# A change to a kernel

A Trainium2 kernel in raw Bass. Each change is traced through the code before it is run; then its result is given, and at the end why.

## The inputs

The reference program's inputs, by name, type and shape:

~~~text
x: float32 [8, 256, 128]
ctx_1024: float32 [8, 64, 128]
mask_SxS2_if1: int32 [256, 64]
mask_BxS2_bk0: bool [8, 64]
L0_xattn_w_sim: float32 [384]
L0_xattn_b_sim: float32 [1]
L0_xattn_W_qv: float32 [512, 128]
L0_xattn_b_qv: float32 [128]
L0_ffn_gate_w: float32 [128, 8]
L0_ffn_gate_b: float32 [8]
L0_ffn_w1: float32 [8, 128, 512]
L0_ffn_b1: float32 [8, 512]
L0_ffn_w2: float32 [8, 512, 128]
L0_ffn_b2: float32 [8, 128]
L1_xattn_Wq: float32 [128, 128]
L1_xattn_bq: float32 [128]
L1_xattn_Wk: float32 [128, 128]
L1_xattn_bk: float32 [128]
L1_xattn_Wv: float32 [128, 128]
L1_xattn_bv: float32 [128]
L1_xattn_Wo: float32 [128, 128]
L1_xattn_bo: float32 [128]
L1_ffn_bn_gamma: float32 [128]
L1_ffn_bn_beta: float32 [128]
L1_ffn_w_q: float32 [2048, 128]
L1_ffn_keys_p: float32 [8, 32, 2, 128]
L1_ffn_down: float32 [8192, 128]
L1_ffn_up: float32 [8192, 128]
L2_xattn_q_w: float32 [128, 128]
L2_xattn_q_b: float32 [128]
L2_xattn_kv_w: float32 [128, 256]
L2_xattn_kv_b: float32 [256]
L2_xattn_proj_w: float32 [128, 128]
L2_xattn_proj_b: float32 [128]
L2_ffn_router_w0: float32 [128, 32]
L2_ffn_wg0: float32 [32, 128, 64]
L2_ffn_wu0: float32 [32, 128, 64]
L2_ffn_wd0: float32 [32, 64, 128]
L2_ffn_router_w1: float32 [128, 32]
L2_ffn_wg1: float32 [32, 128, 64]
L2_ffn_wu1: float32 [32, 128, 64]
L2_ffn_wd1: float32 [32, 64, 128]
L3_xattn_Wq: float32 [128, 1024]
L3_xattn_bq: float32 [1024]
L3_xattn_Wk: float32 [128, 1024]
L3_xattn_bk: float32 [1024]
L3_xattn_Wv: float32 [128, 1024]
L3_xattn_bv: float32 [1024]
L3_xattn_Wo: float32 [1024, 128]
L3_xattn_bo: float32 [128]
L3_xattn_ln_gamma: float32 [128]
L3_xattn_ln_beta: float32 [128]
L3_ffn_gate_w: float32 [64, 128]
L3_ffn_gate_bias: float32 [64]
L3_ffn_We_gate: float32 [64, 128, 64]
L3_ffn_We_up: float32 [64, 128, 64]
L3_ffn_We_down: float32 [64, 64, 128]
L3_ffn_Ws_gate: float32 [128, 64]
L3_ffn_Ws_up: float32 [128, 64]
L3_ffn_Ws_down: float32 [64, 128]
~~~

## The kernel

This version passes the check below. Parts that the changes do not touch are left out, as marked.

~~~python
from contextlib import ExitStack
import concourse.bass as bass
from concourse import mybir
F32 = mybir.dt.float32
F32R = mybir.dt.float32r
BF16 = mybir.dt.bfloat16
I32 = mybir.dt.int32
U32 = mybir.dt.uint32
U8 = mybir.dt.uint8
ALU = mybir.AluOpType
ACT = mybir.ActivationFunctionType
AX = mybir.AxisListType
P = 128
D = 128
B, S, C = 8, 256, 64
T = B * S
NT = T // P
BLK = 512
NB = T // BLK
TPB = BLK // P
H = 16
HC = H * C
# ... lines 23 to 26 left out
E2, E3, FH = 32, 64, 64
# ... lines 28 to 31 left out
class Tally:
    def __init__(self, eng, sem):
        self.eng, self.sem, self.n = eng, sem, 0
    def mark(self, ins):
        ins.then_inc(self.sem, 1)
        self.n = self.n + 1
        return ins
    def wait(self):
        self.eng.wait_ge(self.sem, self.n)
    def settle(self, ins):
        self.mark(ins)
        self.wait()
    def enter(self, i, per):
        self.base, self.per = self.n, per
        self.n = self.base + i * per
    def leave(self, times):
# ... lines 48 to 59 stand in the diff
    with eng.Fori(1, NB - 1) as i:
        for r in range(TPB):
            step(i * TPB + r, r, i)
    for n in range(NT - TPB, NT):
        step(n, n % TPB, NB - 1)
COLS = {}
ROWS = {}
def _place(table, names):
    at = 0
# ... lines 69 to 76 left out
class Core:
    def __init__(self, nc, ctx, dram):
        self.nc, self.ctx, self.dram = nc, ctx, dram
        self.own_sems, self.last_sems = [], []
        self.offset = {}
        def sb(name, shape, dt=F32):
            self.offset[name] = nc.sbuf_base
            return ctx.enter_context(nc.sbuf_tensor(name, shape, dt))
        self.X = sb("X", [P, NT, D])
        self.XN = sb("XN", [P, NT, D])
        self.XT = sb("XT", [P, T])
        self.RA = sb("RA", [P, 12288])
        self.RB = sb("RB", [P, 16384])
        self.RC = sb("RC", [P, 8448])
        self.RW = sb("RW", [P, 4096])
        self.identf = sb("identf", [P, P])
# ... lines 93 to 99 stand in the diff
        self.before = sb("before", [P, G3 * G3])
        self.gates = sb("gates", [P, 2 * E2 + E3])
        self.eps = sb("eps", [P, 1])
        self.cols = sb("cols", [P, NCOLS])
        self.rows = sb("rows", [P, NROWS])
        self.ctxT = sb("ctxT", [P, B * C])
        self.stats = sb("stats", [P, NT, 6])
        self.mom = sb("mom", [P, 8, NT])
        self.region = {"RA": self.RA, "RB": self.RB, "RC": self.RC, "RD": self.RD}
        self.PS = ctx.enter_context(nc.psum_tensor("PS", [P, 8, BLK], F32))
        self.PB = self.PS[:].bitcast(BF16)
    def rounded(self, name, region, at, width, partitions=P):
        return self.nc.alloc_sbuf_tensor_at(name, [partitions, width], F32R, offset=self.offset[region] + 4 * at)[:]
    def sem(self, name):
        self.own_sems.append(self.nc.alloc_semaphore(name=name))
        return self.own_sems[-1]
    def lasting_sem(self, name):
        return self.ctx.enter_context(self.nc.semaphore(name))
    def clear_last(self, pool):
        if self.last_sems:
            self.nc.clear_and_free_semaphores(self.last_sems)
        self.last_sems, self.own_sems = self.own_sems, []
    def col(self, name, k=0):
        at, _ = COLS[name]
        return self.cols[:, at + k:at + k + 1]
    def row(self, name):
        at, width = ROWS[name]
        return self.rows[:, at:at + width]
def over(ap, axis, n):
    ap = ap.unsqueeze(axis)
    shape = list(ap.shape)
    shape[axis] = n
    return ap.broadcast_to(shape)
class Norm:
    def __init__(self, k, name, src, turn=True, counted=False):
        self.k, self.src, self.turn = k, src, turn
        self.counted = counted
        self.var_ready = k.sem(f"{name}_var_ready")
        self.std_ready = k.sem(f"{name}_std_ready")
        self.xn_ready = k.sem(f"{name}_xn_ready")
        self.xt_turned = k.sem(f"{name}_xt_turned")
        self.xt_ready = k.sem(f"{name}_xt_ready")
def count_tile(dve, k, src, t, added, n, paced):
    dve.wait_ge(added, n)
    if paced is not None and not isinstance(n, int):
        dve.sem_inc(paced, 1)
    return dve.bn_stats(k.stats[:, t, :], src[:, t, :])
def norm_vector(dve, k, nm, own, loaded=None, between=None):
    st, mom = k.stats, k.mom
# ... lines 149 to 168 left out
def norm_scalar(act, k, nm, first=None, high=None):
# ... lines 170 to 181 left out
    def __init__(self, k, name, src, region, at, counted=False):
        super().__init__(k, name, src, counted=counted)
        self.XH, self.XL = k.rounded(f"{name}_x_high", region, at, T), k.rounded(f"{name}_x_rest", "XN", 0, T)
        self.xh_ready, self.xl_ready = k.sem(f"{name}_xh_ready"), k.sem(f"{name}_xl_ready")
# ... lines 186 to 193 left out
def norm_tensor(pe, k, nm, behind=None):
    for t in range(NT):
        pe.wait_ge(nm.xn_ready, t + 1)
        mm = pe.transpose(k.PS[:, t // TPB, bass.ts(t % TPB, P)], k.XN[:, t, :], k.identf[:])
# ... lines 198 to 204 left out
    nc, dram = k.nc, k.dram
    k.made, k.zeroed = k.lasting_sem("constants_made"), k.lasting_sem("zeroed")
# ... lines 207 to 210 left out
    k.att_loaded, k.keys_loaded = k.lasting_sem("att_loaded"), k.lasting_sem("keys_loaded")
    k.l2f_loaded, k.l3x_loaded = k.lasting_sem("l2f_loaded"), k.lasting_sem("l3x_loaded")
    k.l3f_loaded, k.l3d_loaded = k.lasting_sem("l3f_loaded"), k.lasting_sem("l3d_loaded")
# ... lines 214 to 228 left out
        def _(sp):
            xv = dram["x"].rearrange("(t p) d -> p t d", p=P)
            for q in range(NB):
                sp.dma_start(k.X[:, 4 * q:4 * q + 4, :], xv[:, 4 * q:4 * q + 4, :]).then_inc(k.x_loaded[q], 16)
        @block.gpsimd
        def _(pool):
            own = Tally(pool, k.made)
            own.settle(pool.memset(k.identf[:], 0.0))
            own.settle(pool.affine_select(out=k.identf[:], in_=k.identf[:], compare_op=ALU.not_equal, fill=1.0,
                                          base=0, pattern=[[-1, P]], channel_multiplier=1))
def loads(sp, k):
    dram = k.dram
# ... lines 241 to 245 left out
    sp.dma_start(k.ctxK, dram["ctxK"]).then_inc(k.l0x_loaded, 16)
    sp.dma_start(k.Wqv, dram["Wqv"]).then_inc(k.l0x_loaded, 16)
    sp.dma_start(k.W1_0, dram["w1_0"]).then_inc(k.w1_loaded, 16)
    sp.dma_start(k.W2_0, dram["w2_0"]).then_inc(k.l0f_loaded, 16)
    sp.dma_start(k.b2_0, dram["b2_0"]).then_inc(k.l0f_loaded, 16)
    sp.dma_start(k.gw0, dram["gw0"]).then_inc(k.l0f_loaded, 16)
    for n in range(2):
        sp.dma_start(k.Wa[n], dram[f"wa{n + 1}"]).then_inc(k.att_loaded, 16)
    sp.dma_start(k.mask1, dram["mask1"]).then_inc(k.att_loaded, 16)
    sp.dma_start(k.RC[:, 7936:8064].bitcast(I32),
                 dram["mask2"].broadcast_to([P, B * C // 4])).then_inc(k.att_loaded, 16)
    sp.dma_start(k.RC[:, 0:2048], dram["w_q"]).then_inc(k.keys_loaded, 16)
    sp.dma_start(k.RC[:, 2048:2560], dram["keysT"]).then_inc(k.keys_loaded, 16)
    sp.dma_start(k.RC[:, 2560:3584], dram["downT"]).then_inc(k.keys_loaded, 16)
    sp.dma_start(k.RC[:, 3584:4608], dram["up"]).then_inc(k.keys_loaded, 16)
# ... lines 261 to 267 stand in the diff
    dve.tensor_scalar(k.mask1_add, k.mask1, 0, FAR, ALU.is_equal, ALU.mult).then_inc(k.masks_made, 1)
    dve.tensor_scalar(k.mask2_add, k.mask2, 0, FAR, ALU.not_equal, ALU.mult).then_inc(k.masks_made, 1)
def constants(pool, k, own):
    own.settle(pool.iota(k.iota[:], pattern=[[1, E2]], base=0, channel_multiplier=0,
                         allow_small_or_imprecise_dtypes=True))
# ... lines 273 to 279 stand in the diff
                                  base=P // H - 1, pattern=[[P // H, H]], channel_multiplier=-1))
    own.settle(pool.tensor_tensor(k.head8[:], k.head16[:, 0:H // 2], k.head16[:, H // 2:], ALU.add))
# ... lines 282 to 289 stand in the diff
class Pieces:
    def __init__(self, k, name, region, at, pieces, rows=P):
        self.pieces = []
        for n, (width, rest_region, rest_at) in enumerate(pieces):
            self.pieces.append((k.region[region][0:rows, at:at + width],
                                k.rounded(f"{name}_high{n}", region, at, width, rows),
# ... lines 296 to 302 left out
    def pair(self, at, width=P):
        return self.cut(at, width)[1:]
class Split:
    def __init__(self, k, name):
        self.rounded, self.subtracted = k.sem(f"{name}_rounded"), k.sem(f"{name}_subtracted")
        self.ready, self.paced = k.sem(f"{name}_parts_split"), k.sem(f"{name}_paced")
    def round(self, act, span):
        whole, high, rest = span
        act.activation(rest, whole, ACT.Copy).then_inc(self.rounded, 1)
    def subtract(self, pool, n, span):
        whole, high, rest = span
        pool.wait_ge(self.rounded, n + 1)
        pool.sem_inc(self.paced, 1)
        pool.tensor_tensor(rest, whole, rest, ALU.subtract).then_inc(self.subtracted, 1)
    def finish(self, act, n, span):
        whole, high, rest = span
        act.wait_ge(self.subtracted, n + 1)
        act.sem_inc(self.paced, 1)
        act.activation(high, whole, ACT.Copy).then_inc(self.ready, 1)
def keep_busy(pe, k, bank, times):
    for _ in range(times):
        pe.matmul(k.PS[:, bank, 0:P], k.identf[:], k.identf[:], start=True, stop=True)
def similarity_attention(k):
    nc, PS, RB = k.nc, k.PS, k.RB
    nm = Norm(k, "l0x", k.X)
# ... lines 328 to 334 left out
    vec, gps = k.sem("l0x_vector"), k.sem("l0x_gpsimd")
    w_ready, sim_ready = k.sem("l0x_w_ready"), k.sem("l0x_sim_ready")
    max_ready, shifted, exped = k.sem("l0x_max_ready"), k.sem("l0x_shifted"), k.sem("l0x_exped")
# ... lines 338 to 342 left out
    out_done, biased, x_added = k.sem("l0x_out_done"), k.sem("l0x_biased"), k.sem("l0x_x_added")
# ... lines 344 to 360 left out
    SIM, MT, BC, HC = 4, 6, 6, 7
# ... lines 362 to 365 left out
        def _(sp):
            loads(sp, k)
# ... lines 368 to 516 left out
    def __init__(self, gate, up, down, bias=0.0, spread=None, fresh=True):
        self.gate, self.up, self.down, self.bias = gate, up, down, bias
        self.spread, self.fresh = spread, fresh
        self.rows = gate[0].shape[1]
# ... lines 521 to 526 left out
    def __init__(self, k, name, pieces, width, loaded, count):
        super().__init__(k, name)
        self.pieces, self.width, self.loaded, self.count = pieces, width, loaded, count
    def span(self, i, r):
        return tuple(a[:, bass.ts(i, self.width)] for a in self.pieces[r])
class Later(Split):
    def __init__(self, k, name, first, jobs, needs):
        super().__init__(k, name)
        self.first, self.jobs, self.needs = first, jobs, needs
    def need(self, pe, what, c):
        if (what, c) in self.needs:
            pe.wait_ge(self.ready, self.needs[what, c])
class Experts:
    GATE, UP, ACC, TURN = 0, 2, 6, 7
    def __init__(self, k, name, passes, func, nm, ring, later=None):
        self.k, self.passes, self.func = k, passes, func
        self.nm, self.XH, self.XL, self.later = nm, nm.XH, nm.XL, later
        region, at = ring
# ... lines 545 to 556 left out
        self.out_added = k.sem(f"{name}_out_added")
        self.paced, self.paced_count = k.sem(f"{name}_paced"), k.sem(f"{name}_paced_count")
# ... lines 559 to 607 left out
    k, K, PS = e.k, e.K, e.k.PS
    def down(j, c, st):
        pe.wait_ge(e.hidden_ready, j * K + c + 1)
        rows = slice(0, st.rows)
        product3(pe, PS[:, e.ACC, :], st.down, (e.HIGH[c][rows, :], e.REST[c][rows, :]),
                 start=(c == 0 and extra is None), stop=(c == K - 1)).then_inc(e.down_done, 1)
    def turn():
        for r in range(TPB):
            mm = pe.transpose(PS[:, e.TURN, bass.ts(r, P)], e.OT[:, bass.ts(r, P)], k.identf[:])
        mm.then_inc(e.out_turned, 1)
    def block(j, i, g, steps, before):
        first = isinstance(j, int) and j == 0
# ... lines 620 to 660 left out
    PS, K = e.k.PS, e.K
# ... lines 662 to 690 left out
def experts_vector(dve, e, count=True):
    k, PS, K = e.k, e.k.PS, e.K
# ... lines 693 to 731 left out
def experts_sync(sp, e, r, between=None):
# ... lines 733 to 736 left out
    for at, (g, i, c, n) in enumerate(e.spread_steps()):
# ... lines 738 to 742 left out
        first, count = e.passes[g][c].spread
        rows = over(r.kept[first:first + count, bass.ts(i, BLK)], 0, P // count)
# ... lines 745 to 758 left out
class Route:
    LOGITS, TURN = 4, 4
    def __init__(self, k, name, experts, groups):
        self.k, self.E, self.G, self.R = k, experts, groups, NT * groups
        n = NT * groups * experts
        RB = k.RB
        self.rows = lambda at: RB[:, at:at + n].rearrange("p (r e) -> p r e", e=experts)
        self.L, self.W, self.T1, self.T2 = (self.rows(at) for at in (0, 1024, 2048, 3072))
        self.top = RB[:, 5632:5632 + 8 * self.R].rearrange("p (r j) -> p r j", j=8)
        self.at = RB[:, 5888:5888 + 8 * self.R].bitcast(U32).rearrange("p (r j) -> p r j", j=8)
# ... lines 769 to 771 left out
        self.kept = k.nc.dram_tensor(f"{name}_kept", (groups * experts, T), F32, kind="Internal").ap()
        self.kept_ready = [k.sem(f"{name}_kept_ready{q}") for q in range(NB)]
        self.logits_ready = k.sem(f"{name}_logits_ready")
        self.shifted = k.sem(f"{name}_route_shifted")
        self.exped = k.sem(f"{name}_route_exped")
# ... lines 777 to 784 left out
        mm = pe.matmul(r.logits[:, bass.ts(t, w)], k.XT[:, bass.ts(t, P)], gate, start=True, stop=True)
# ... lines 786 to 822 left out
        mm = pe.transpose(k.PS[0:r.G * r.E, r.TURN + t // TPB, bass.ts(t % TPB, P)], w, k.identf[:])
# ... lines 824 to 829 left out
def gelu_experts(k):
    nm, r = SplitNorm(k, "l0f", k.X, "RB", 8320, counted=True), Route(k, "l0f", E0, 1)
# ... lines 832 to 836 left out
    vec = k.sem("l0f_vector")
    def bias2(pe, i):
        pe.matmul(k.PS[:, ex.ACC, :], k.b2_0, r.WT[:, bass.ts(i, BLK)], start=True, stop=False)
    with k.nc.Block() as block:
        @block.sync
        def _(sp):
            experts_sync(sp, ex, r)
        @block.gpsimd
        def _(pool):
            k.clear_last(pool)
            experts_gpsimd(pool, ex)
        @block.vector
        def _(dve):
            own = Tally(dve, vec)
            nm.vector(dve, own)
            route_top2(dve, k, r, own, k.row("gate_b"), renormalise=True)
            experts_vector(dve, ex)
        @block.scalar
        def _(act):
            norm_scalar(act, k, nm, high=nm.high)
            route_exp(act, r)
            act.preload_act_table(ex.func)
            experts_scalar(act, ex, r)
        @block.tensor
        def _(pe):
# ... lines 862 to 1164 stand in the diff
    s = lambda what: k.sem(f"l{n}x_{what}")
    vec, gps, bv_loaded = s("vector"), s("gpsimd"), s("bv_loaded")
    v_ready, v_biased, v_placed, k_ready, k_placed = s("v_ready"), s("v_biased"), s("v_placed"), s("k_ready"), s("k_placed")
    bk_masked, q_ready, q_stored, biased = s("bk_masked"), s("q_ready"), s("q_stored"), s("biased")
    score_ready, shifted, exped, p_turned, p_stored = s("score_ready"), s("shifted"), s("exped"), s("p_turned"), s("p_stored")
    pv_ready, scaled, out_ready, out_added = s("pv_ready"), s("scaled"), s("out_ready"), s("out_added")
    wq, wk, wv, wo = (wa[:, m, :] for m in range(4))
# ... lines 1172 to 1174 left out
    QT = RB[:, 6144:8192]
    SS = [RB[:, 8192 + HC * r:8192 + HC * (r + 1)] for r in range(4)]
    PT = [RB[:, 12288 + HC * r:12288 + HC * (r + 1)] for r in range(2)]
    rec = [RB[:, 14336 + P * r:14336 + P * (r + 1)] for r in range(2)]
    oT = [RB[:, 14592 + P * r:14592 + P * (r + 1)] for r in range(2)]
    Vb = RB[:, 14848:15872].rearrange("p (b t e) -> p b t e", b=B, t=4)
    bv = k.RW[:, 0:D]
    top = [k.RW[:, 128 + H * r:128 + H * (r + 1)] for r in range(2)]
    masked_bk = k.RW[:, 160:160 + H // 2]
    TURN, PV, OUT, KB = 4, 6, 7, 7
    score = [PS[:, 2 * r:2 * r + 2, :].rearrange("p a f -> p (a f)") for r in range(2)]
    turn_ps = PS[:, TURN:TURN + 2, :].rearrange("p a f -> p (a f)")
    v_ps = turn_ps.rearrange("p (b t e) -> p b t e", b=B, t=4)
    heads = lambda a: a.rearrange("p (h c) -> p h c", c=C)
    scale = (D // H) ** -0.5
    with nc.Block() as block:
        @block.sync
        def _(sp):
            sp.dma_start(bv, k.dram[f"bv{n}"].broadcast_to([P, D])).then_inc(bv_loaded, 16)
            if before:
                before(sp)
# ... lines 1196 to 1254 left out
            def store_q(q):
                act.wait_ge(q_ready, q + 1)
                act.activation(QT[:, bass.ts(q, BLK)], PS[:, PV + q % 2, :], ACT.Identity,
                               bias=k.col(f"bq{n}")).then_inc(q_stored, 1)
# ... lines 1259 to 1263 left out
            def exp(t):
                act.wait_ge(shifted, t + 1)
                act.activation(SS[t % 4], SS[t % 4], ACT.Exp, scale=scale).then_inc(exped, 1)
# ... lines 1267 to 1375 left out
def product_keys(k):
    nc, PS, RA, RB, RC = k.nc, k.PS, k.RA, k.RB, k.RC
    nm = Norm(k, "l1f", k.X, counted=True)
    s = lambda what: k.sem(f"l1f_{what}")
    vec, paced = s("vector"), s("paced")
# ... lines 1381 to 1385 left out
    m_ready, out_ready, out_added = s("m_ready"), s("out_ready"), s("out_added")
# ... lines 1387 to 1400 left out
    mv, bstd, brstd, scale, shift, tmp = (k.mom[:, j, 0:2] for j in range(6))
    OUT, SP, Z, WF = 6, 7, 6, 7
# ... lines 1403 to 1441 left out
            def add_out(n):
                dve.wait_ge(out_ready, n + 1)
                dve.tensor_tensor(k.X[:, n, :], k.X[:, n, :], PS[:, OUT, 0:D], ALU.add).then_inc(out_added, 1)
# ... lines 1445 to 1591 left out
    ahead = Ahead(k, "l2f_first", [k.l2f_first.cut(at, n // 4) for at in range(0, n, n // 4)], n // 16,
                  k.l2f_loaded, 96)
    narrow_attention(k, 2, k.Wa[1], k.mask2_add, False, before=load, ahead=ahead)
def silu_experts(k):
    nm, r = SplitNorm(k, "l2f", k.X, "RB", 8320, counted=True), Route(k, "l2f", E2, 2)
# ... lines 1597 to 1612 left out
    vec = k.sem("l2f_vector")
    with k.nc.Block() as block:
# ... lines 1615 to 1624 left out
        def _(pool):
            k.clear_last(pool)
            experts_gpsimd(pool, ex)
# ... lines 1628 to 1634 left out
        def _(act):
# ... lines 1636 to 1640 left out
        def _(pe):
            norm_tensor(pe, k, nm, behind=lambda b: route_logits(pe, k, r, nm, k.gates[:, 0:2 * E2], b))
            experts_tensor(pe, ex, r)
class PostNorm:
    def __init__(self, k):
        self.k, self.nm, self.shifted = k, Norm(k, "l3y", k.XN, turn=False, counted=True), k.sem("l3y_shifted")
    def vector(self, dve, own, out_added):
        k = self.k
        dve.wait_ge(out_added, NT)
        norm_vector(dve, k, self.nm, own)
        dve.wait_ge(self.nm.xn_ready, NT)
        own.settle(dve.tensor_tensor(k.XN[:], k.XN[:], over(k.row("ln_gamma"), 1, NT), ALU.mult))
        dve.wait_ge(self.shifted, 1)
        dve.tensor_tensor(k.X[:], k.X[:], k.XN[:], ALU.add)
    def scalar(self, act):
        norm_scalar(act, self.k, self.nm)
    def gpsimd(self, pool):
# ... lines 1658 to 1685 stand in the diff
    groups = lambda a: full(a).rearrange("p (g e) -> p g e", e=GE)
    four = lambda a: full(a).rearrange("p (t g h) -> p t g h", g=G3, h=G3)
    small = k.RB[:, 8320:8320 + 8 * NT * G3].rearrange("p (n g) -> p n g", n=8)
    total, rank, low = (small[:, n, :] for n in range(3))
    pg = lambda a: a.rearrange("p (t g) -> p t g", g=G3)
    dve.wait_ge(r.exped, 1)
# ... lines 1692 to 1731 left out
    nm, r = SplitNorm(k, "l3f", k.X, "RA", 5376), Route(k, "l3f", E2, 2)
# ... lines 1733 to 1737 left out
    pair = lambda at: k.l3f_first.pair(at) if at < 7168 else tail.pair(at - 7168)
# ... lines 1739 to 1751 left out
    vec = k.sem("l3f_vector")
# ... lines 1753 to 1767 left out
        def _(pool):
            k.clear_last(pool)
            later.subtract(pool, 0, later.first[0])
            experts_gpsimd(pool, ex)
# ... lines 1772 to 1788 left out
        def _(pe):
            norm_tensor(pe, k, nm, behind=lambda b: route_logits(pe, k, r, nm, k.gates[:, 2 * E2:2 * E2 + E3], b))
            experts_tensor(pe, ex, r)
# ... lines 1792 to 1841 left out
    col = lambda z: z.reshape(-1, P).T
# ... lines 1843 to 1858 left out
    dram = {}
    for name, a in arrays.items():
        dram[name] = nc.dram_tensor(f"in_{name}", a.shape, _mybir.dt.from_np(a.dtype), kind="ExternalInput").ap()
# ... lines 1862 to 1865 left out
~~~

## The check

Each version is built for the chip and then run in the instruction-level simulator with its race detector on. The run must end, and the outputs must be finite and agree with the reference within bounds. A version can fail by a data race, a semaphore race, a deadlock, NaN or inf, wrong values, a read of memory that it has not written, or a refusal by the build. The simulator fills memory that was never written with NaN and refuses most reads of bytes that still belong to an earlier tile. The race detector takes semaphore waits and drains, with what follows from them, as order. Queue order serves between TensorE's matmuls and transposes, except in the row-tile case below; on another engine it does not order a compute instruction's write after an earlier compute instruction's read, whatever the distance. It also counts as data races, when nothing orders them, two engines on one PSUM bank and 32-partition quadrant, reads included; two matmuls from different row tiles of one tiling mode into one bank and quadrant; and two Pool instructions in which different Q7 cores both read or both write the same 16 partitions, the cores being counted from each operand's start partition. A wait on an engine's compute instruction covers its earlier compute instructions. Most reads of SBUF or PSUM bytes last written under another tensor's name are refused, padding included.

## Change 1, to the kernel above

~~~diff
--- before.py
+++ after.py
@@ -48,12 +48,6 @@
         self.n = self.base + times * self.per
 def known(n, least):
     return not isinstance(n, int) or n >= least
-def rolled(eng, total, unroll, step):
-    for n in range(unroll):
-        step(n, n)
-    with eng.Fori(1, total // unroll) as i:
-        for r in range(unroll):
-            step(i * unroll + r, r)
 def run_tiles(eng, step):
     for n in range(TPB):
         step(n, n, 0)
@@ -93,7 +87,6 @@
         self.identb = sb("identb", [P, P], BF16)
         self.RD = sb("RD", [P, 3584])
         self.head16 = sb("head16", [P, H])
-        self.head2 = sb("head2", [P, 2])
         self.head8 = sb("head8", [P, H // 2])
         self.vmask = sb("vmask", [P, 2, 32])
         self.iota = sb("iota", [P, E2])
@@ -261,7 +254,6 @@
 def fills(dve, k):
     dve.memset(k.eps[:], EPS).then_inc(k.zeroed, 1)
     dve.memset(k.head16[:], 1.0).then_inc(k.zeroed, 1)
-    dve.memset(k.head2[:], 0.0).then_inc(k.zeroed, 1)
     dve.memset(k.vmask[:], 0.0).then_inc(k.zeroed, 1)
 def additive_masks(dve, k):
     dve.wait_ge(k.att_loaded, 64)
@@ -273,7 +265,7 @@
     own.settle(pool.memset(k.identb[:], 0.0))
     own.settle(pool.affine_select(out=k.identb[:], in_=k.identb[:], compare_op=ALU.not_equal, fill=1.0, base=0,
                                   pattern=[[-1, P]], channel_multiplier=1))
-    pool.wait_ge(k.zeroed, 4)
+    pool.wait_ge(k.zeroed, 3)
     own.settle(pool.affine_select(out=k.head16[:], in_=k.head16[:], compare_op=ALU.is_ge, fill=0.0, base=0,
                                   pattern=[[-(P // H), H]], channel_multiplier=1))
     own.settle(pool.affine_select(out=k.head16[:], in_=k.head16[:], compare_op=ALU.is_ge, fill=0.0,
@@ -282,8 +274,6 @@
     for s in range(2):
         for u in range(2):
             own.settle(pool.memset(k.vmask[64 * s:64 * s + 64, u, 8 * (2 * u + s):8 * (2 * u + s) + 8], 1.0))
-    own.settle(pool.memset(k.head2[0:64, 0:1], 1.0))
-    own.settle(pool.memset(k.head2[64:P, 1:2], 1.0))
     own.settle(pool.memset(k.before[:], 1.0))
     own.settle(pool.affine_select(out=k.before[:], in_=k.before[:], compare_op=ALU.is_gt, fill=0.0, base=0,
                                   pattern=[[1, G3], [-1, G3]], channel_multiplier=0))
@@ -862,303 +852,6 @@
             pe.wait_ge(k.l0f_loaded, 48)
             norm_tensor(pe, k, nm, behind=lambda b: route_logits(pe, k, r, nm, k.gw0, b))
             experts_tensor(pe, ex, r, extra=bias2)
-class Heads:
-    def __init__(self, name, chunks, wq, wk, wv, wo, bq, bk, bv, scale, head_mask, QT, VT,
-                 spare, bk_all, counted, mask=None, per_tile=False, ahead=None):
-        self.counted, self.ahead = counted, ahead
-        self.name, self.chunks, self.spare, self.bk_all = name, chunks, spare, bk_all
-        self.wq, self.wk, self.wv, self.wo = wq, wk, wv, wo
-        self.bq, self.bk, self.bv, self.scale = bq, bk, bv, scale
-        self.head_mask, self.QT, self.VT = head_mask, QT, VT
-        self.mask, self.per_tile = mask, per_tile
-def heads_attention(k, hd, bias_row, weights_loaded, before=None, after=None, late=None):
-    nc, PS = k.nc, k.PS
-    nm = Norm(k, hd.name, k.X, counted=hd.counted)
-    target = k.XN if after else k.X
-    s = lambda what: k.sem(f"{hd.name}_{what}")
-    vec = s("vector")
-    k_ready, v_ready, v_biased, bk_masked = s("k_ready"), s("v_ready"), s("v_biased"), s("bk_masked")
-    k_masked, paced = (s("k_masked_vector"), s("k_masked_scalar")), s("paced")
-    v_spread, vw_ready, vw_stored = s("v_spread"), s("vw_ready"), s("vw_stored")
-    q_ready, q_stored, score_ready, shifted = s("q_ready"), s("q_stored"), s("score_ready"), s("shifted")
-    exped, summed, normed, p_turned, p_stored = s("exped"), s("summed"), s("normed"), s("p_turned"), s("p_stored")
-    out_ready, out_added, biased = s("out_ready"), s("out_added"), s("biased")
-    NC, HPC = hd.chunks, H // hd.chunks
-    Kall = k.RB[:, 0:8192].rearrange("p (b h c) -> p b h c", b=B, h=H)
-    Kflat = k.RB[:, 0:8192].rearrange("p (b n) -> p b n", b=B)
-    VW = k.RB[:, 8192:16384].rearrange("p (b c n) -> p b c n", b=B, n=D)
-    VWflat = k.RB[:, 8192:16384].rearrange("p (b n) -> p b n", b=B)
-    SS = hd.spare + [k.RW[:, bass.ts(r, HC)] for r in range(2)]
-    PT = k.RW[:, 2 * HC:3 * HC]
-    VM = SS[2:4]
-    small = k.RW[:, 3 * HC:]
-    top, tot, rec = ([small[:, at + H * r:at + H * (r + 1)] for r in range(4)] for at in (512, 576, 640))
-    PTB, OUT, Q = 4, 6, 7
-    score = [PS[:, 2 * r:2 * r + 2, :].rearrange("p a f -> p (a f)") for r in range(2)]
-    vw_ps = [PS[:, 4 + 2 * r:6 + 2 * r, :].rearrange("p a f -> p (a f)") for r in range(2)]
-    turn_ps = PS[:, PTB:PTB + 2, :].rearrange("p a f -> p (a f)")
-    masked_bk = small[:, 704:704 + H]
-    key_jobs = [(c, range(HPC)) for c in range(NC)] if NC > 1 else [(0, range(0, H // 2)), (0, range(H // 2, H))]
-    key_bank = lambda n: PS[:, n % 2, :].rearrange("p (b c) -> p b c", b=B)
-    JOBS = max(1, NC // 2)
-    CPJ = NC // JOBS
-    def query_bank(b, j, ahead):
-        return Q if not ahead else 2 + j % 2 if b == 0 else Q - j % 2
-    with nc.Block() as block:
-        if before is not None:
-            @block.sync
-            def _(sp):
-                before(sp)
-                if late:
-                    late(sp, out_added)
-        @block.vector
-        def _(dve):
-            own = Tally(dve, vec)
-            dve.tensor_tensor(masked_bk.rearrange("p (n h) -> p n h", n=NC), over(hd.bk_all, 2, HPC),
-                              over(hd.head_mask, 1, NC), ALU.mult).then_inc(bk_masked, 1)
-            norm_vector(dve, k, nm, own)
-            if after:
-                dve.wait_ge(nm.xt_turned, NB)
-            dve.wait_ge(nm.xn_ready, NT)
-            dve.tensor_tensor(target[:], target[:], over(k.row(bias_row), 1, NT), ALU.add).then_inc(biased, 1)
-            for n, (c, heads) in enumerate(key_jobs):
-                if n % 2 == 0:
-                    dve.wait_ge(k_ready, n + 1)
-                    for h in heads:
-                        ins = dve.tensor_scalar(Kall[:, :, c * HPC + h, :], key_bank(n), hd.bk(c),
-                                                hd.head_mask[:, h:h + 1], ALU.add, ALU.mult)
-                    ins.then_inc(k_masked[0], 1)
-            def add_out(n):
-                dve.wait_ge(out_ready, n + 1)
-                x = target[:, n, :]
-                dve.tensor_tensor(x, x, PS[:, OUT, 0:D], ALU.add).then_inc(out_added, 1)
-            def total(n, r):
-                dve.wait_ge(exped, n + 1)
-                own.settle(dve.tensor_reduce(tot[r], SS[r].rearrange("p (h c) -> p h c", c=C), AX.X, ALU.add))
-                dve.reciprocal(rec[r], tot[r]).then_inc(summed, 1)
-            def step(n, r):
-                dve.wait_ge(score_ready, n + 1)
-                if isinstance(n, int) and n == 2:
-                    dve.wait_ge(vw_ready, B)
-                if known(n, 4):
-                    dve.wait_ge(p_turned, n - 3)
-                sv = score[r % 2].rearrange("p (h c) -> p h c", c=C)
-                own.settle(dve.tensor_reduce(top[r], sv, AX.X, ALU.max))
-                dve.tensor_tensor(SS[r].rearrange("p (h c) -> p h c", c=C), sv, over(top[r], 2, C),
-                                  ALU.subtract).then_inc(shifted, 1)
-                if known(n, 1):
-                    total(n - 1, (r - 1) % 4)
-                if isinstance(n, int) and n == 3:
-                    dve.wait_ge(biased, 1)
-                if known(n, 3):
-                    add_out(n - 3)
-                if known(n, 4):
-                    count_tile(dve, k, target, n - 4, out_added, n - 3, paced)
-            for n in range(4):
-                step(n, n)
-            with dve.Fori(1, NT // 4) as i:
-                own.enter(i - 1, 8)
-                for r in range(4):
-                    step(i * 4 + r, r)
-            own.leave(NT // 4 - 1)
-            total(NT - 1, 3)
-            for n in range(NT - 3, NT):
-                add_out(n)
-                count_tile(dve, k, target, n - 1, out_added, n, paced)
-            own.settle(count_tile(dve, k, target, NT - 1, out_added, NT, paced))
-            if after:
-                after.vector(dve, own, out_added)
-        @block.scalar
-        def _(act):
-            def store_values():
-                act.preload_act_table(ACT.Exp)
-                for c in range(NC):
-                    act.wait_ge(v_ready, c + 1)
-                    act.activation(hd.VT[:, c, :], PS[:, 6 + c % 2, :], ACT.Identity,
-                                   bias=hd.bv(c)).then_inc(v_biased, 1)
-            def store_vw(b):
-                act.wait_ge(vw_ready, b + 1)
-                act.activation(VWflat[:, b, :], vw_ps[b % 2], ACT.Copy).then_inc(vw_stored, 1)
-            norm_scalar(act, k, nm, first=store_values)
-            act.wait_ge(bk_masked, 1)
-            for n, (c, heads) in enumerate(key_jobs):
-                if n % 2:
-                    act.wait_ge(k_ready, n + 1)
-                    for h in heads:
-                        at = c * HPC + h
-                        ins = act.activation(Kall[:, :, at, :], key_bank(n), ACT.Identity,
-                                             bias=masked_bk[:, at:at + 1], scale=hd.head_mask[:, h:h + 1])
-                    ins.then_inc(k_masked[1], 1)
-            def store_q(b, slot, j, ahead=False):
-                act.wait_ge(q_ready, b * JOBS + j + 1)
-                bank = query_bank(b, j, ahead)
-                for c in range(CPJ):
-                    ins = act.activation(hd.QT[slot][:, j * CPJ + c, :], PS[:, bank, bass.ts(c, S)], ACT.Identity,
-                                         bias=hd.bq(j * CPJ + c))
-                ins.then_inc(q_stored, 1)
-            def exp(n, r):
-                act.wait_ge(shifted, n + 1)
-                act.activation(SS[r], SS[r], ACT.Exp, scale=hd.scale).then_inc(exped, 1)
-            def step(n, r, ahead):
-                for b, slot, j in ahead:
-                    store_q(b, slot, j)
-                act.wait_ge(p_turned, n + 1)
-                if known(n, 1):
-                    act.wait_ge(out_ready, n)
-                act.activation(PT, turn_ps, ACT.Copy).then_inc(p_stored, 1)
-                if not isinstance(n, int) or n + 2 < NT:
-                    exp(n + 2, (r + 2) % 4)
-                if hd.ahead:
-                    if not isinstance(n, int) or n + 2 < NT:
-                        hd.ahead.round(act, hd.ahead.span(step.i + (r + 2) // 4, (r + 2) % 4))
-                    hd.ahead.finish(act, n, hd.ahead.span(step.i, r))
-            for j in range(JOBS):
-                store_q(0, 0, j, ahead=True)
-            for b in range(B):
-                store_vw(b)
-                if b in (2, 4):
-                    exp(b // 2 - 1, b // 2 - 1)
-            for j in range(JOBS):
-                store_q(1, 1, j, ahead=True)
-            if hd.ahead:
-                act.wait_ge(hd.ahead.loaded, hd.ahead.count)
-                for r in range(2):
-                    hd.ahead.round(act, hd.ahead.span(0, r))
-            attention_steps(act, step, JOBS)
-            if after:
-                after.scalar(act)
-        @block.gpsimd
-        def _(pool):
-            k.clear_last(pool)
-            pool.wait_ge(v_biased, NC)
-            def spread_values(b, r):
-                if known(b, 2):
-                    pool.wait_ge(vw_ready, b - 1)
-                if NC == 1:
-                    v = over(hd.VT[:, 0, bass.ts(b, C)], 1, H)
-                    m = over(hd.head_mask, 2, C)
-                    o = VM[r].rearrange("p (h c) -> p h c", c=C)
-                else:
-                    v = over(hd.VT[:, :, bass.ts(b, C)], 2, HPC)
-                    m = over(over(hd.head_mask, 1, NC), 3, C)
-                    o = VM[r].rearrange("p (n h c) -> p n h c", h=HPC, c=C)
-                pool.tensor_tensor(o, v, m, ALU.mult).then_inc(v_spread, 1)
-            rolled(pool, B, 2, spread_values)
-            with pool.Fori(0, NT // 4) as i:
-                for r in range(4):
-                    pool.wait_ge(summed, i * 4 + r + 1)
-                    sv = SS[r].rearrange("p (h c) -> p h c", c=C)
-                    pool.tensor_tensor(sv, sv, over(rec[r], 2, C), ALU.mult).then_inc(normed, 1)
-                    if hd.ahead:
-                        hd.ahead.subtract(pool, i * 4 + r, hd.ahead.span(i, r))
-            if after:
-                after.gpsimd(pool)
-        @block.tensor
-        def _(pe):
-            for sm, n in weights_loaded:
-                pe.wait_ge(sm, n)
-            for c in range(NC):
-                if c >= 2:
-                    pe.wait_ge(v_biased, c - 1)
-                pe.matmul(PS[:, 6 + c % 2, :], hd.wv(c), k.ctxT[:], start=True, stop=True).then_inc(v_ready, 1)
-            def value_products(b):
-                pe.wait_ge(v_spread, b + 1)
-                if b >= 2:
-                    pe.wait_ge(vw_stored, b - 1)
-                for c in range(8):
-                    mm = pe.matmul(vw_ps[b % 2][:, bass.ts(c, D)], VM[b % 2][:, bass.ts(c, P)], hd.wo(c),
-                                   start=True, stop=True)
-                mm.then_inc(vw_ready, 1)
-            norm_tensor(pe, k, nm)
-            pe.wait_ge(nm.xt_ready, 2)
-            for n, (c, heads) in enumerate(key_jobs):
-                if n >= 2:
-                    pe.wait_ge(k_masked[n % 2], n // 2)
-                pe.matmul(PS[:, n % 2, :], hd.wk(c), k.ctxT[:], start=True, stop=True).then_inc(k_ready, 1)
-            pe.wait_ge(nm.xt_ready, NB)
-            def make_q(b, slot, j, ahead=False):
-                if not ahead:
-                    pe.wait_ge(q_stored, b * JOBS + j)
-                elif j >= 2:
-                    pe.wait_ge(q_stored, b * JOBS + j - 1)
-                bank = query_bank(b, j, ahead)
-                for c in range(CPJ):
-                    mm = pe.matmul(PS[:, bank, bass.ts(c, S)], hd.wq(j * CPJ + c), k.XT[:, bass.ts(b, S)],
-                                   start=True, stop=True)
-                mm.then_inc(q_ready, 1)
-            def scores(n, b, r):
-                pe.wait_ge(q_stored, (b + 1) * JOBS)
-                q = lambda c, slot=r // 2: hd.QT[slot][:, c, bass.ts(r % 2, P)]
-                to = score[r % 2]
-                if known(n, 2):
-                    pe.wait_ge(shifted, n - 1)
-                masked = hd.mask is not None
-                if NC == 1:
-                    for half in range(2):
-                        mm = pe.matmul(to[:, bass.ts(half, BLK)], q(0), Kflat[:, b, bass.ts(half, BLK)],
-                                       start=True, stop=not masked)
-                        if masked:
-                            m = hd.mask[:, r % 2, :] if hd.per_tile else hd.mask[:, b, :]
-                            mm = pe.matmul(to[:, bass.ts(half, BLK)].rearrange("p (h c) -> p h c", c=C),
-                                           k.identb[:], over(m, 1, H // 2), start=False, stop=True)
-                else:
-                    for c in range(NC):
-                        mm = pe.matmul(to[:, bass.ts(c, P)], q(c), Kflat[:, b, bass.ts(c, P)], start=True, stop=True)
-                mm.then_inc(score_ready, 1)
-            def turn(n, r):
-                pe.wait_ge(normed, n + 1)
-                if known(n, 1):
-                    pe.wait_ge(p_stored, n)
-                for c in range(8):
-                    mm = pe.transpose(turn_ps[:, bass.ts(c, P)], SS[r][:, bass.ts(c, P)], k.identf[:])
-                mm.then_inc(p_turned, 1)
-            def output(n, b):
-                pe.wait_ge(p_stored, n + 1)
-                if known(n, 1):
-                    pe.wait_ge(out_added, n)
-                for c in range(8):
-                    mm = pe.matmul(PS[:, OUT, 0:D], PT[:, bass.ts(c, P)], VW[:, b, c, :],
-                                   start=(c == 0), stop=(c == 7))
-                mm.then_inc(out_ready, 1)
-            def step(n, r, ahead):
-                if not isinstance(n, int) or n + 2 < NT:
-                    scores(n + 2, step.b0 + (r + 2) // 2, (r + 2) % 4)
-                for job in ahead[:1]:
-                    make_q(*job)
-                turn(n, r)
-                for job in ahead[1:]:
-                    make_q(*job)
-                if known(n, 1):
-                    output(n - 1, step.b0 + (r - 1) // 2)
-            for j in range(JOBS):
-                make_q(0, 0, j, ahead=True)
-            for b in (0, 1):
-                value_products(b)
-            for sm in k_masked:
-                pe.wait_ge(sm, len(key_jobs) // 2)
-            scores(0, 0, 0)
-            scores(1, 0, 1)
-            for b in range(2, B):
-                value_products(b)
-            pe.wait_ge(vw_stored, B)
-            for j in range(JOBS):
-                make_q(1, 1, j, ahead=True)
-            attention_steps(pe, step, JOBS)
-            output(NT - 1, B - 1)
-def attention_steps(eng, step, jobs):
-    def ahead(b, r):
-        share = range(0, (jobs + 1) // 2) if r % 2 == 0 else range((jobs + 1) // 2, jobs)
-        return [(b + 2 + r // 2, r // 2, j) for j in share]
-    for n in range(4):
-        step.b0, step.i = 0, 0
-        step(n, n, ahead(0, n))
-    with eng.Fori(1, NT // 4 - 1) as i:
-        step.b0, step.i = i * 2, i
-        for r in range(4):
-            step(i * 4 + r, r, ahead(i * 2, r))
-    for r in range(4):
-        step.b0, step.i = B - 2, NT // 4 - 1
-        step(NT - 4 + r, r, [])
 def narrow_attention(k, n, wa, mask, per_tile, before=None, ahead=None):
     nc, PS, RB = k.nc, k.PS, k.RB
     nm = Norm(k, f"l{n}x", k.X, counted=(n == 1))
@@ -1658,28 +1351,228 @@
         k = self.k
         pool.tensor_tensor(k.X[:], k.X[:], over(k.row("ln_beta"), 1, NT), ALU.add).then_inc(self.shifted, 1)
 def attention_3(k):
-    def load(sp):
-        sp.wait_ge(k.keys_loaded, 64)
-        sp.wait_ge(k.att_loaded, 64)
-        sp.dma_start(k.RC[:, 0:4096], k.dram["wg3"]).then_inc(k.l3f_loaded, 16)
-        sp.dma_start(k.RC[:, 4096:8192], k.dram["wu3"]).then_inc(k.l3f_loaded, 16)
-        sp.dma_start(k.RC[:, 8192:8256], k.dram["wgs3"]).then_inc(k.l3f_loaded, 16)
-        sp.dma_start(k.RC[:, 8256:8320], k.dram["wus3"]).then_inc(k.l3f_loaded, 16)
-        sp.dma_start(k.RC[0:FH, 8320:8448], k.dram["wds3"]).then_inc(k.l3f_loaded, 16)
-    w = [k.RA[:, bass.ts(n, 1024)] for n in range(4)]
-    chunk = lambda a: lambda c: a[:, bass.ts(c, P)]
-    QT = [k.RA[:, bass.ts(2 + r, 2048)].rearrange("p (c q) -> p c q", c=8) for r in range(2)]
-    VT = k.RA[:, 8192:12288].rearrange("p (c n) -> p c n", c=8)
+    nc, PS, RA, RB, RW = k.nc, k.PS, k.RA, k.RB, k.RW
+    nm, post = Norm(k, "l3x", k.X, counted=True), PostNorm(k)
+    s = lambda what: k.sem(f"l3x_{what}")
+    vec, biased = s("vector"), s("biased")
+    v_ready, v_stored, k_ready, k_stored = s("v_ready"), s("v_stored"), s("k_ready"), s("k_stored")
+    vw_ready, vw_stored = s("vw_ready"), (s("vw_stored_scalar"), s("vw_stored_vector"))
+    q_ready, q_stored, score_ready, shifted = s("q_ready"), s("q_stored"), s("score_ready"), s("shifted")
+    exped, summed, normed, p_turned, p_stored = s("exped"), s("summed"), s("normed"), s("p_turned"), s("p_stored")
+    out_ready, out_added = s("out_ready"), s("out_added")
+    wq, wk, wv, wo = (RA[:, bass.ts(n, 1024)].rearrange("p (c m) -> p c m", c=8) for n in range(4))
+    KT = RB[:, 0:4096].rearrange("p (c n) -> p c n", c=8)
+    VT = RB[:, 4096:8192].rearrange("p (c n) -> p c n", c=8)
+    VW = RB[:, 8192:16384].rearrange("p (b j d) -> p b j d", b=B, d=D)
+    QT = [RA[:, 4096 + 2048 * r:6144 + 2048 * r].rearrange("p (c q) -> p c q", c=8) for r in range(2)]
+    SS = [RA[:, 1024:2048], RA[:, 2048:3072], RW[:, 0:HC], RW[:, HC:2 * HC]]
+    PT = RW[:, 2 * HC:3 * HC]
+    top, tot, rec = ([RW[:, at + H * r:at + H * (r + 1)] for r in range(4)] for at in (3584, 3648, 3712))
+    TURN, OUT, Q = 4, 6, 7
+    pair = lambda n: PS[:, n:n + 2, :].rearrange("p a f -> p (a f)")
+    score, turn_ps, vw_ps = [pair(0), pair(2)], pair(TURN), [pair(4), pair(6)]
+    heads = lambda a: a.rearrange("p (h c) -> p h c", c=C)
+    JOBS = 4
+    query_bank = lambda b, j: 6 + j % 2 if b < 2 else Q
     k.l3f_first = Pieces(k, "l3f_first", "RC", 0, [(3584, "RA", 8192), (3584, "RD", 0)])
     ahead = Ahead(k, "l3f_first", [k.l3f_first.cut(at, 1792) for at in range(0, 7168, 1792)], 448, k.l3f_loaded, 80)
-    hd = Heads("l3x", 8, chunk(w[0]), chunk(w[1]), chunk(w[2]), chunk(w[3]),
-               lambda c: k.col("bq3", c), lambda c: k.col("bk3", c), lambda c: k.col("bv3", c),
-               64 ** -0.5, k.head2[:], QT, VT, w[1:3],
-               k.cols[:, COLS["bk3"][0]:COLS["bk3"][0] + 8], counted=True, ahead=ahead)
-    def load_down(sp, out_added):
-        sp.wait_ge(out_added, NT)
-        sp.dma_start(k.RB[:, 12288:16384], k.dram["wd3"]).then_inc(k.l3d_loaded, 16)
-    heads_attention(k, hd, "bo3", [(k.l3x_loaded, 64)], before=load, after=PostNorm(k), late=load_down)
+    with nc.Block() as block:
+        @block.sync
+        def _(sp):
+            sp.wait_ge(k.keys_loaded, 64)
+            sp.wait_ge(k.att_loaded, 64)
+            sp.dma_start(k.RC[:, 0:4096], k.dram["wg3"]).then_inc(k.l3f_loaded, 16)
+            sp.dma_start(k.RC[:, 4096:8192], k.dram["wu3"]).then_inc(k.l3f_loaded, 16)
+            sp.dma_start(k.RC[:, 8192:8256], k.dram["wgs3"]).then_inc(k.l3f_loaded, 16)
+            sp.dma_start(k.RC[:, 8256:8320], k.dram["wus3"]).then_inc(k.l3f_loaded, 16)
+            sp.dma_start(k.RC[0:FH, 8320:8448], k.dram["wds3"]).then_inc(k.l3f_loaded, 16)
+            sp.wait_ge(out_added, NT)
+            sp.dma_start(k.RB[:, 12288:16384], k.dram["wd3"]).then_inc(k.l3d_loaded, 16)
+        @block.vector
+        def _(dve):
+            own = Tally(dve, vec)
+            norm_vector(dve, k, nm, own)
+            dve.wait_ge(nm.xt_turned, NB)
+            dve.wait_ge(nm.xn_ready, NT)
+            dve.tensor_tensor(k.XN[:], k.XN[:], over(k.row("bo3"), 1, NT), ALU.add).then_inc(biased, 1)
+            def add_out(t):
+                dve.wait_ge(out_ready, t + 1)
+                if t == 0:
+                    dve.wait_ge(biased, 1)
+                dve.tensor_tensor(k.XN[:, t, :], k.XN[:, t, :], PS[:, OUT, 0:D], ALU.add).then_inc(out_added, 1)
+            def total(t):
+                dve.wait_ge(exped, t + 1)
+                own.settle(dve.tensor_reduce(tot[t % 4], heads(SS[t % 4]), AX.X, ALU.add))
+                dve.reciprocal(rec[t % 4], tot[t % 4]).then_inc(summed, 1)
+            for t in range(NT):
+                dve.wait_ge(score_ready, t + 1)
+                if t >= 4:
+                    dve.wait_ge(p_turned, t - 3)
+                own.settle(dve.tensor_reduce(top[t % 4], heads(score[t % 2]), AX.X, ALU.max))
+                dve.tensor_tensor(heads(SS[t % 4]), heads(score[t % 2]), over(top[t % 4], 2, C),
+                                  ALU.subtract).then_inc(shifted, 1)
+                if t < 2:
+                    for b in range(2 * t + 1, B, 4):
+                        dve.wait_ge(vw_ready, b + 1)
+                        dve.tensor_copy(VW[:, b].rearrange("p j d -> p (j d)"), vw_ps[1]).then_inc(vw_stored[1], 1)
+                if t >= 1:
+                    total(t - 1)
+                if t >= 3:
+                    add_out(t - 3)
+                if t >= 4:
+                    own.mark(count_tile(dve, k, k.XN, t - 4, out_added, t - 3, None))
+            total(NT - 1)
+            for t in range(NT - 3, NT):
+                add_out(t)
+                own.mark(count_tile(dve, k, k.XN, t - 1, out_added, t, None))
+            own.settle(count_tile(dve, k, k.XN, NT - 1, out_added, NT, None))
+            post.vector(dve, own, out_added)
+        @block.scalar
+        def _(act):
+            act.wait_ge(nm.var_ready, 1)
+            act.activation(k.mom[:, 6, :], k.mom[:, 4, :], ACT.Sqrt, bias=k.eps[:, 0:1],
+                           scale=1.0 / D).then_inc(nm.std_ready, 1)
+            act.preload_act_table(ACT.Exp)
+            for c in range(8):
+                act.wait_ge(v_ready, c + 1)
+                act.activation(VT[:, c, :], PS[:, 4 + c % 2, :], ACT.Identity,
+                               bias=k.col("bv3", c)).then_inc(v_stored, 1)
+                act.wait_ge(k_ready, c + 1)
+                act.activation(KT[:, c, :], PS[:, 6 + c % 2, :], ACT.Identity,
+                               bias=k.col("bk3", c)).then_inc(k_stored, 1)
+            for q in range(NB):
+                act.wait_ge(nm.xt_turned, q + 1)
+                act.activation(k.XT[:, bass.ts(q, BLK)], PS[:, q, :], ACT.Copy).then_inc(nm.xt_ready, 1)
+            def store_q(b, j):
+                act.wait_ge(q_ready, b * JOBS + j + 1)
+                for c in range(2):
+                    ins = act.activation(QT[b % 2][:, 2 * j + c, :], PS[:, query_bank(b, j), bass.ts(c, S)],
+                                         ACT.Identity, bias=k.col("bq3", 2 * j + c))
+                ins.then_inc(q_stored, 1)
+            def exp(t):
+                act.wait_ge(shifted, t + 1)
+                act.activation(SS[t % 4], SS[t % 4], ACT.Exp, scale=64 ** -0.5).then_inc(exped, 1)
+            for j in range(JOBS):
+                store_q(0, j)
+            for b in range(0, B, 2):
+                act.wait_ge(vw_ready, b + 1)
+                act.activation(VW[:, b].rearrange("p j d -> p (j d)"), vw_ps[0], ACT.Copy).then_inc(vw_stored[0], 1)
+                if b == 2:
+                    exp(0)
+            exp(1)
+            for j in range(JOBS):
+                store_q(1, j)
+            act.wait_ge(ahead.loaded, ahead.count)
+            for t in range(2):
+                ahead.round(act, ahead.span(0, t))
+            for t in range(NT):
+                if t // 2 + 2 < B:
+                    for j in (2 * (t % 2), 2 * (t % 2) + 1):
+                        store_q(t // 2 + 2, j)
+                act.wait_ge(p_turned, t + 1)
+                if t >= 1:
+                    act.wait_ge(out_ready, t)
+                act.activation(PT, turn_ps, ACT.Copy).then_inc(p_stored, 1)
+                if t + 2 < NT:
+                    exp(t + 2)
+                    ahead.round(act, ahead.span((t + 2) // 4, (t + 2) % 4))
+                ahead.finish(act, t, ahead.span(t // 4, t % 4))
+            post.scalar(act)
+        @block.gpsimd
+        def _(pool):
+            k.clear_last(pool)
+            for t in range(NT):
+                pool.wait_ge(summed, t + 1)
+                pool.tensor_tensor(heads(SS[t % 4]), heads(SS[t % 4]), over(rec[t % 4], 2, C),
+                                   ALU.mult).then_inc(normed, 1)
+                ahead.subtract(pool, t, ahead.span(t // 4, t % 4))
+            post.gpsimd(pool)
+        @block.tensor
+        def _(pe):
+            pe.wait_ge(k.l3x_loaded, 64)
+            for c in range(8):
+                if c >= 2:
+                    pe.wait_ge(v_stored, c - 1)
+                pe.matmul(PS[:, 4 + c % 2, :], wv[:, c, :], k.ctxT[:], start=True, stop=True).then_inc(v_ready, 1)
+                if c >= 2:
+                    pe.wait_ge(k_stored, c - 1)
+                pe.matmul(PS[:, 6 + c % 2, :], wk[:, c, :], k.ctxT[:], start=True, stop=True).then_inc(k_ready, 1)
+            norm_tensor(pe, k, nm)
+            def make_q(b, j):
+                if b == 0 and j >= 2:
+                    pe.wait_ge(q_stored, j - 1)
+                if b == 1 and j >= 2:
+                    pe.wait_ge(q_stored, JOBS + j - 1)
+                if b >= 2:
+                    pe.wait_ge(q_stored, b * JOBS + j)
+                for c in range(2):
+                    mm = pe.matmul(PS[:, query_bank(b, j), bass.ts(c, S)], wq[:, 2 * j + c, :],
+                                   k.XT[:, bass.ts(b, S)], start=True, stop=True)
+                mm.then_inc(q_ready, 1)
+            def scores(t):
+                b = t // 2
+                if t >= 2:
+                    pe.wait_ge(shifted, t - 1)
+                for c in range(8):
+                    pe.wait_ge(q_stored, b * JOBS + c // 2 + 1)
+                    for h in range(2):
+                        rows = slice(64 * h, 64 * h + 64)
+                        mm = pe.matmul(score[t % 2][:, BLK * h + C * c:BLK * h + C * (c + 1)],
+                                       QT[b % 2][rows, c, bass.ts(t % 2, P)], KT[rows, c, bass.ts(b, C)],
+                                       start=True, stop=True)
+                mm.then_inc(score_ready, 1)
+            def fold(b):
+                if b >= 2:
+                    pe.wait_ge(vw_stored[b % 2], b // 2)
+                for jj in range(4):
+                    for h in range(2):
+                        for half in range(2):
+                            rows, j, c = slice(64 * h, 64 * h + 64), 4 * h + jj, 2 * jj + half
+                            mm = pe.matmul(vw_ps[b % 2][64 * half:64 * half + 64, bass.ts(j, D)],
+                                           VT[rows, c, bass.ts(b, C)], wo[rows, c, :], start=True, stop=True)
+                mm.then_inc(vw_ready, 1)
+            def turn(t):
+                pe.wait_ge(normed, t + 1)
+                if t >= 1:
+                    pe.wait_ge(p_stored, t)
+                for c in range(8):
+                    mm = pe.transpose(turn_ps[:, bass.ts(c, P)], SS[t % 4][:, bass.ts(c, P)], k.identf[:])
+                mm.then_inc(p_turned, 1)
+            def output(t):
+                pe.wait_ge(p_stored, t + 1)
+                if t >= 1:
+                    pe.wait_ge(out_added, t)
+                for j in range(8):
+                    mm = pe.matmul(PS[:, OUT, 0:D], PT[:, bass.ts(j, P)], VW[:, t // 2, j, :],
+                                   start=(j == 0), stop=(j == 7))
+                mm.then_inc(out_ready, 1)
+            pe.wait_ge(k_stored, 8)
+            pe.wait_ge(nm.xt_ready, 1)
+            for j in range(JOBS):
+                make_q(0, j)
+            pe.wait_ge(nm.xt_ready, NB)
+            fold(0)
+            scores(0)
+            scores(1)
+            pe.wait_ge(q_stored, JOBS)
+            for b in range(1, B):
+                fold(b)
+            for m in range(2):
+                pe.wait_ge(vw_stored[m], B // 2)
+            for j in range(JOBS):
+                make_q(1, j)
+            for t in range(NT):
+                if t + 2 < NT:
+                    scores(t + 2)
+                jobs = (2 * (t % 2), 2 * (t % 2) + 1) if t // 2 + 2 < B else ()
+                for j in jobs[:1]:
+                    make_q(t // 2 + 2, j)
+                turn(t)
+                for j in jobs[1:]:
+                    make_q(t // 2 + 2, j)
+                if t >= 1:
+                    output(t - 1)
+            output(NT - 1)
 def route_grouped(dve, k, r, own):
     full = lambda a: a.rearrange("p r e -> p (r e)")
     tokens = lambda a: full(a).rearrange("p (t e) -> p t e", e=E3)
~~~

### Trace

1. The diff, hunk by hunk.
 - `rolled` goes.
 - `head2`, its SBUF tile and its memsets in `fills` and `constants` go, and the `k.zeroed` wait drops from 4 to 3.
 - `Heads`, `heads_attention` and `attention_steps` go.
 - `attention_3` is rewritten in place. RA holds the weights, SS[0], SS[1] and QT. RB holds KT, VT and VW. RW holds SS[2], SS[3], PT and the small columns. PSUM uses banks 0-3 for scores, 4-5 for turns, 6 for output and 7 for queries; folds use 4-5 and 6-7. New semaphores are `v_stored`, `k_stored` and the pair `vw_stored`; loops become Python `range`.

2. Does the `zeroed` count still match? `fills` now has memsets of eps, head16 and vmask, each incrementing by 1, so the total is 3. `pool.wait_ge(k.zeroed, 3)` equals it. The printed users of `head2` all go with the diff. This closes.

3. Is the head order consistent? `scores` writes head (c, h) at column 512h + 64c, position 8h + c. `turn` block j = 4h + jj takes positions 8h + 2jj and 8h + 2jj + 1, that is c = 2jj + half. `fold` writes `vw_ps[b % 2][64 * half:..., bass.ts(j, D)]` from `c = 2 * jj + half` and the same `rows`. For h = 1, jj = 2, half = 1: j = 6, c = 5, and PT block 6, partitions 64-127, holds position 13 = 8 + 5. They agree.

4. Do row tiles share a bank? In `scores`, h = 0 writes the first bank of the pair and h = 1 the second (BLK = 512 fp32). In `fold`, j = 4h + jj with D = 128 gives columns 0-511 for h = 0 and 512-1023 for h = 1, again one bank per row tile. The Trainium skill's PSUM page says collisions go by bank and quadrant, so distinct banks are safe. Every one of these matmuls has start and stop True, so no partial sum depends on the cleared bits.

5. Operands and writers before readers. VT and KT are written by ACT under RB; `pe.wait_ge(k_stored, 8)` covers both, because each `k_stored` follows its `v_stored` on ACT. SS[0] lies on wk and SS[1] on wv. DVE first writes SS[0] after `score_ready` 1, which TensorE raises after all wk and wv matmuls; the Trainium skill's TensorE page says matmuls complete in program order. The operands of `scores` and `fold` start at partitions 0 or 64, as do the fold outputs, which fit tile positions.

6. PSUM reuse before the folds. `make_q(0, j)` uses banks 6, 7, 6, 7. Job 2 waits `q_stored` 1 and job 3 waits 2, so each bank is read before reuse. Scores 0 and 1 use banks 0-3, freed by `pe.wait_ge(nm.xt_ready, NB)`. `fold(0)` uses banks 4-5, freed by v stores. `pe.wait_ge(q_stored, JOBS)` frees banks 6-7 for `fold(1)`. Nothing is open here.

7. The fold hand-over. TensorE runs `for b in range(1, B): fold(b)` with B = 8, and `pe.wait_ge(vw_stored[b % 2], b // 2)` for b >= 2. The even copies belong to ACT, `for b in range(0, B, 2)`: 0, 2, 4, 6 in order. The odd ones belong to DVE: `if t < 2: for b in range(2 * t + 1, B, 4)`. For t = 0 this is b = 1, 5. For t = 1 it is b = 3, 7. Is the DVE order 1, 5, 3, 7 compatible with folds issued 1, 3, 5, 7 into one PSUM pair?

8. Running it by hand.
 - fold(0): `vw_ready` = 1, then scores 0 and 1 are issued.
 - fold(1): `vw_ready` = 2.
 - ACT copies b = 0: `vw_stored[0]` = 1. fold(2) needs 1: `vw_ready` = 3.
 - DVE, t = 0: `score_ready` 1, reduce, subtract, `shifted` = 1. It waits `vw_ready` 2 and copies b = 1: `vw_stored[1]` = 1.
 - DVE, still t = 0: b = 5 waits `vw_ready` 6.
 - fold(3) needs `vw_stored[1]` >= 1, met: `vw_ready` = 4.
 - ACT copies b = 2: `vw_stored[0]` = 2, then `exp(0)`, whose `shifted` 1 is there. fold(4) needs 2: `vw_ready` = 5.
 - fold(5) needs `vw_stored[1]` >= 5 // 2 = 2. The value is 1.

9. Can anything raise `vw_stored[1]` to 2? Its one increment is on the DVE `tensor_copy`, and the next such copy is b = 5, behind `wait_ge(vw_ready, 6)`. `vw_ready` rises only at the end of a fold, and the sixth is fold(5). TensorE waits for DVE and DVE for TensorE. ACT copies b = 4 at `vw_ready` 5, then waits for `vw_ready` 7 at b = 6. Pool waits for `summed` 1, which DVE would raise only in `total(0)` at t = 1. SP waits for `out_added` 16 after its first loads. No engine can move.

10. Could the schedule avoid it? Each engine's queue holds these waits in program order, and the counts are fixed Python integers, so the cycle does not depend on timing.

11. Remaining places. SS slot reuse waits `p_turned` t - 3; `rec` reuse follows from the same wait through `normed`; the out bank is guarded by `out_added` and `out_ready`. `ahead` rounds 2 in advance and finishes on `subtracted` t + 1. The wd3 load into RB 12288:16384 waits `out_added` 16. The marked `bn_stats` add to `own.n`, so `settle` counts agree. The hidden parts of `norm_vector` and `norm_tensor` do not bear on the cycle.

12. Weighing. Layout, bank and memory checks before the folds close. The wait cycle between fold(5) and the DVE copy of b = 5 is met on every schedule, before any attention output is made. The forecast is a hang in `attention_3`, with `vw_ready` at 5 and the vector's `vw_stored` at 1.

Verdict before the run: it deadlocks (chance of passing: 3 in 100).

### Result

The version deadlocked.

~~~text
DeadlockException: Deadlock detected!
simulate(): machine quiescent with 65 timeline(s) still parked — deadlock:
  core 0 I-10683: parked on SemWait { wait: SyncWait { sync_type: semaphore, id: 152, ant_name: Some("l3x_out_added"), wait_mode: sem_ge_imm, wait_value: Some(16), wait_reg: None }, receive_overhead_ns: 0 }
  core 0 I-10723: parked on SemWait { wait: SyncWait { sync_type: semaphore, id: 135, ant_name: Some("l3x_vw_ready"), wait_mode: sem_ge_imm, wait_value: Some(6), wait_reg: None }, receive_overhead_ns: 7 }
  core 0 I-11029: parked on SemWait { wait: SyncWait { sync_type: semaphore, id: 135, ant_name: Some("l3x_vw_ready"), wait_mode: sem_ge_imm, wait_value: Some(7), wait_reg: None }, receive_overhead_ns: 8 }
[cut]
~~~

## Trying a fix

Step 9 found it. The parked wait on l3x_vw_ready for 6 is the vector's before copying b = 5; the wait for 7 is the scalar's at b = 6; l3x_out_added for 16 is SP's. The message is cut before TensorE's wait. The vector must copy 1, 3, 5, 7 in fold order.

~~~diff
--- before.py
+++ after.py
@@ -1413,5 +1413,5 @@
                                   ALU.subtract).then_inc(shifted, 1)
                 if t < 2:
-                    for b in range(2 * t + 1, B, 4):
+                    for b in range(4 * t + 1, 4 * t + 5, 2):
                         dve.wait_ge(vw_ready, b + 1)
                         dve.tensor_copy(VW[:, b].rearrange("p j d -> p (j d)"), vw_ps[1]).then_inc(vw_stored[1], 1)
~~~

Tile 0 now copies b = 1 and 3, tile 1 copies 5 and 7, so folds 3, 5 and 7 find the vector's counts 1, 2 and 3. The scalar's exp(0) needs shifted 1, raised before these copies, and exp(1) needs shifted 2, raised before copy 5. The total stays four copies. The remaining risk is a race or value fault in the rewritten tile loop or left-out norm code that the deadlock hid. Chance of passing: 83 in 100.

The patched version passed the check.

The run confirms that the deadlock is gone and that no race or value fault that this check catches was hidden behind it; the patched version was not run on a chip. The patch cures the fault and adds no wait: the four copies only change places. No other printed place needs mending.

## Why change 1 failed

The rule comes from the code: a counted wait is met only if enough of its increments can come first, so where each refill of a buffer waits for the copy of the fill before it, the buffer's one reader has to drain it in the order in which it is refilled. Before the change one loop on ACT, `for b in range(B)` with `store_vw(b)`, drained every fold in the order in which TensorE made it. A chip would hang too: the order of these waits does not depend on timing, and the Trainium skill's hang page lists unsatisfiable semaphore waits as a cause (not run).

The trace in hindsight. The forecast was right, and steps 8 and 9 decided it. The patched version, which changes only the copy order, settles that the layout, bank and operand checks of steps 3 to 6 hid no fault that this check catches. Step 11 left `norm_vector` and `norm_tensor` aside as left-out lines; the verdict did not rest on them.

To carry over. When one engine drains a buffer that another refills under counted waits, list the consumer's order across its whole loop beside the producer's order, and check that each refill's required count comes from copies that can precede it.
